# A change to a kernel

A Trainium2 kernel in raw Bass. Each change is traced through the code before it is run; then its result is given, and at the end why.

## The reference

~~~python
import numpy as np
import jax
import jax.numpy as jnp
def _softmax(x, axis=-1):
    return jax.nn.softmax(x, axis=axis)
def _gelu(x):
    return jax.nn.gelu(x, approximate=True)
def _silu(x):
    return jax.nn.silu(x)
def _sigmoid(x):
    return jax.nn.sigmoid(x)
def _layernorm(x, axis=-1, eps=1e-05):
    m = jnp.mean(x, axis=axis, keepdims=True)
    v = jnp.var(x, axis=axis, keepdims=True)
    return (x - m) / jnp.sqrt(v + eps)
def _scatter_add(tgt, idx, src, axis=0):
    return tgt.at[idx].add(src)
def _segment_sum(src, seg, n):
    return jax.ops.segment_sum(src, seg, n)
kernel_name = 'mk_adj_preln_d1_adj_r2_e39c36'
def setup_inputs(seed: int=0):
    np.random.seed(seed)
    _w = jnp.asarray
    def _rec_inputs():
        import jax
        import jax.numpy as jnp
        _gk = jax.random.key(seed)
        x = -0.0005207 + 1.001 * jax.random.normal(jax.random.fold_in(_gk, 1), (4096, 128), jnp.float32)
        _w = (1.0 + jnp.arange(4096, dtype=jnp.float32)) ** (-0.5)
        _w = _w / _w.mean()
        _pij = jnp.clip(0.00390625 * _w[:, None] * _w[None, :], 0.0, 1.0)
        _a = jax.random.uniform(jax.random.fold_in(_gk, 2), (4096, 4096)) < _pij
        adj = _a.astype(jnp.int32)
        return (x, adj)
    x, adj = _rec_inputs()
    def _L0_gnn_setup():
        import jax, jax.numpy as jnp
        import numpy as np
        ALPHA = 0.2
        NEG_INF = -9000000000000000.0
        key = jax.random.key(seed)
        k1, k2, k3, k4 = jax.random.split(key, 4)
        N, F_in, F_out = (4096, 128, 128)
        x = jax.random.normal(k1, (N, F_in), dtype=jnp.float32)
        adj = jax.random.randint(k2, (N, N), 0, 2, dtype=jnp.int32)
        W = jax.random.normal(k3, (F_in, F_out), dtype=jnp.float32) * (1.0 / np.sqrt(F_in))
        a = jax.random.normal(k4, (2 * F_out, 1), dtype=jnp.float32) * 0.05
        return {'x': x, 'adj': adj, 'W': W, 'a': a}
    _L0_gnn_all = _L0_gnn_setup()
    _L0_gnn_in = {k: v for k, v in _L0_gnn_all.items() if k in ('W', 'a')}
    del _L0_gnn_all
    return {'x': x, 'adj': adj, 'L0_gnn_W': _L0_gnn_in['W'], 'L0_gnn_a': _L0_gnn_in['a']}
def reference(x, adj, L0_gnn_W, L0_gnn_a):
    import jax
    import jax.numpy as jnp
    def _L0_gnn_ref(x, adj, W, a):
        import jax, jax.numpy as jnp
        import numpy as np
        ALPHA = 0.2
        NEG_INF = -9000000000000000.0
        h = x @ W
        F_out = h.shape[1]
        a1 = a[:F_out, 0]
        a2 = a[F_out:, 0]
        s1 = h @ a1
        s2 = h @ a2
        e = jax.nn.leaky_relu(s1[:, None] + s2[None, :], negative_slope=ALPHA)
        scores = jnp.where(adj > 0, e, NEG_INF)
        attention = jax.nn.softmax(scores, axis=1)
        h_prime = attention @ h
        return jax.nn.elu(h_prime)
    h = jnp.maximum(_layernorm(x, axis=-1), 0.0)
    x = x + _L0_gnn_ref(h, adj, L0_gnn_W, L0_gnn_a)
    return x
_drawn_inputs = setup_inputs
def setup_inputs(seed=0):
    import zlib
    import numpy as np
    out = dict(_drawn_inputs(seed))
    spreads = {}
    factors = {}
    for name, (base, spread) in spreads.items():
        noise = np.random.default_rng([zlib.crc32(name.encode()), seed]).standard_normal(out[name].shape)
        drawn = base * np.exp(spread * noise) if base else spread * noise
        out[name] = jnp.asarray(drawn.astype(out[name].dtype))
    for name, factor in factors.items():
        out[name] = (out[name] * factor).astype(out[name].dtype)
    return out
~~~

## The kernel

This version passes the check below. Parts that the changes do not touch are left out, as marked.

~~~python
import concourse.bass as bass
from concourse import mybir
from contextlib import ExitStack
def gat_kernel(nc: bass.Bass, x: bass.AP, adj: bass.AP, adjT: bass.AP, W: bass.AP, wT: bass.AP, a: bass.AP,
               out: bass.AP):
    import math
    fp32 = mybir.dt.float32
    fp16 = mybir.dt.float16
    bf16 = mybir.dt.bfloat16
    i32 = mybir.dt.int32
    ALU = mybir.AluOpType
    ACT = mybir.ActivationFunctionType
    AX = mybir.AxisListType
    P = 128
    N, F = x.shape
    T = N // P
    GT = 4
    G = T // GT
    CHUNK = (1, 1, 2, 2, 2)
    C = len(CHUNK)
    UNITS = ((0, 1), (1, 2), (2, 4), (4, 6), (6, 7), (7, 8))
    ST = 8
    S = T // ST
    SC = ST * P
    SH = SC // 2
    HB = ST // 2
    QB = ST // 4
    R = 16
    MR = 8
    WR = 8
    XN = 4
    D = F + 1
    S1, NS2, H0, H1 = 0, 1, 2, F + 2
    HC = F + 2
    HW = F + 3
    EPS = 1e-5
    SLOPE = 0.2
    NEG = -9000000000000000.0
    LIFT = 2.0 ** 96
    LOGTOP = 11 * math.log(2.0)
    LOGSCALE = 10 * math.log(2.0)
    TRUNC = 1.0 - 2.0 ** -11
    FP16_TOP = 65000.0
    GB = 2
    GB0 = 4
    LAST = 4
    WARM = 24
    EARLY = 4
    COPY_AT, ELU_AT, ADD_AT, OUT_AT = 5, (9, 11, 13, 15), 2, 20
    TINY = 2.0 ** -76
    MEAN = 2.0 ** -4
    TINY_BLOCK = T - LAST - 1
    SMAX = 3.75
    RUNNING = math.log(2.0)
    NORM2_MAX, NORM2_MIN = 7.5, 2.0 ** -8
    x_v = x.rearrange("(p t) f -> p t f", p=P)
# ... lines 57 to 59 left out
    with ctx:
        def sb(name, shape, dt=fp32):
            return ctx.enter_context(nc.sbuf_tensor(name, shape, dt))
        def sem(name):
            return ctx.enter_context(nc.semaphore(name))
        xs = sb("xs", [P, T, F])
        xm = sb("xm", [P, ST, F])
        ww = sb("ww", [P, HC])
        wT_sb = sb("wT_sb", [P, F])
        a_sb = sb("a_sb", [P, 2])
        ident = sb("ident", [P, P])
# ... lines 71 to 76 left out
        square = sb("square", [P, P])
        mean_rows = sb("mean_rows", [64, D], fp16)
        tiny = sb("tiny", [64, P], bf16)
        hs = sb("hs", [P, T, HW])
        norm2 = sb("norm2", [P, 1])
        low = sb("low", [P, 1])
        runmin = sb("runmin", [P, 1])
# ... lines 84 to 88 left out
        cqp = sb("cqp", [P, T, 2])
# ... lines 90 to 101 left out
        c_rows = en[0:T - ST, 0, :]
        scratch = nc.dram_tensor("c_scratch", [T - ST, P], fp32)
# ... lines 104 to 116 left out
        ps = ctx.enter_context(nc.psum_tensor("ps", [P, 8, 512], fp32))
# ... lines 118 to 121 left out
        w_in = sem("w_in")
# ... lines 123 to 126 left out
        ident_ready = sem("ident_ready")
        consts_ready = sem("consts_ready")
        wa_mm = sem("wa_mm")
        ww_ready = sem("ww_ready")
        norm_ready = sem("norm_ready")
        stats_step = sem("stats_step")
        var_ready = sem("var_ready")
        log_ready = sem("log_ready")
        rstd_ready = sem("rstd_ready")
        shift_ready = sem("shift_ready")
        xn_pool = sem("xn_pool")
        xn_dve = sem("xn_dve")
        xT_ready = sem("xT_ready")
        yT_ready = sem("yT_ready")
        h_mm = sem("h_mm")
        h_act = sem("h_act")
        h_dve = sem("h_dve")
        ysum_ready = sem("ysum_ready")
        mean_mm = sem("mean_mm")
        mean_hi = sem("mean_hi")
        mean_ready = sem("mean_ready")
        low_ready = sem("low_ready")
        low_turned = sem("low_turned")
        bias_ready = sem("bias_ready")
        dve_step = sem("dve_step")
        viol_ready = sem("viol_ready")
# ... lines 153 to 159 left out
        c_copied = sem("c_copied")
        rows_turned = sem("rows_turned")
        rows_ready = sem("rows_ready")
# ... lines 163 to 190 left out
        gen_probs = sem("gen_probs")
        gen_turned = sem("gen_turned")
        gen_copied = sem("gen_copied")
        gen_num = sem("gen_num")
        gen_min = sem("gen_min")
        gen_exp = sem("gen_exp")
        gen_res = sem("gen_res")
        gen_out = sem("gen_out")
        DVE_TILES = [1, 1, 1, 1, 1, 1, 1, 3]
        H_DVE = (6,)
        H_ACT = tuple(g for g in range(G) if g not in H_DVE)
        RUN_GROUPS = G // 2
        block = ctx.enter_context(nc.Block())
        def unit_of(g):
            return [a <= g < b for a, b in UNITS].index(True)
        def h_tiles(g):
            v = ps[:, 2 + 2 * (g % 2):4 + 2 * (g % 2), :].rearrange("p b (k c) -> p (b k) c", k=2)
            return hs[:, g * GT:(g + 1) * GT, 0:HC], v[:, :, 0:HC]
        def wait_h(eng, n):
            if any(g < n for g in H_ACT):
                eng.wait_ge(h_act, len([g for g in H_ACT if g < n]))
            if any(g < n for g in H_DVE):
                eng.wait_ge(h_dve, len([g for g in H_DVE if g < n]))
        def chosen(eng):
            eng.wait_ge(flag_ready, 1)
            return eng.value_load(flag[0:1, 0:1], min_val=0, max_val=1)
        @block.sync
        def _(sp):
            at = 0
            for c in range(C):
                b = slice(at * GT, (at + CHUNK[c]) * GT)
                sp.dma_start(xs[:, b, :], x_v[:, b, :]).then_inc(x_in[c], 16)
                at += CHUNK[c]
# ... lines 224 to 229 left out
            for half in range(2):
                sp.wait_ge(last_res, 2 * half + 2)
                t = (S - 1) * ST + half * HB
                sp.dma_start(out_v[:, t:t + HB, :], res[:, half * HB:(half + 1) * HB, :]).then_inc(last_out, 16)
            general = chosen(sp)
            sp.wait_ge(last_out, 32)
# ... lines 236 to 242 left out
        def _(pool):
            nc.gpsimd.memset(ident[:, :], 0.0).then_inc(ident_zero, 1)
            pool.wait_ge(ident_zero, 1)
            nc.gpsimd.affine_select(out=ident[:, :], in_=ident[:, :], compare_op=ALU.not_equal, fill=1.0,
                                    base=0, pattern=[[-1, P]], channel_multiplier=1).then_inc(ident_ready, 1)
            nc.gpsimd.memset(mean_rows[:, F:D], N * MEAN / 2)
            nc.gpsimd.memset(tiny[:, :], TINY / 32)
            nc.gpsimd.memset(hs[:, :, H1:HW], 1.0).then_inc(consts_ready, 1)
            nc.gpsimd.memset(acc[:, :, F], 1.0).then_inc(acc_free, 1)
            for g in range(G):
# ... lines 253 to 255 left out
                for k in range(GT - DVE_TILES[g]):
                    t = g * GT + k
                    last = nc.gpsimd.tensor_scalar(xn[:, g % XN, k, :], xs[:, t, :], rstd[:, t:t + 1],
                                                   shift[:, t:t + 1], ALU.mult, ALU.add)
                last.then_inc(xn_pool, 1)
            pool.wait_ge(rows_ready, 1)
            pool.dma_start(scratch[:, :], c_rows).then_inc(rows_out, 16)
            pool.wait_ge(rows_out, 16)
            pool.dma_start(cp[:, SC:N], scratch[:, :].rearrange("t q -> (t q)").partition_broadcast(P)).then_inc(c_in, 16)
            with pool.Fori(0, S - 1) as s:
# ... lines 266 to 268 left out
                pool.wait_ge(en_free, s + 1)
                pool.dma_start(out_v[:, bass.ds((s + 1) * ST - ST, ST), :], res[:, :, :]).then_inc(out_done, 16)
                pool.wait_ge(out_done, s * 16 + 16)
            pool.wait_ge(xm_ready, 1)
# ... lines 273 to 284 left out
        def _(pe):
            def turn(g):
                pe.wait_ge(xn_pool, g + 1)
                pe.wait_ge(xn_dve, g + 1)
                if g >= 2:
                    pe.wait_ge(yT_ready, g - 1)
                for k in range(GT):
                    last = nc.tensor.transpose(ps[:, g % 2, k * P:(k + 1) * P], xn[:, g % XN, k, :], ident[:, :])
                last.then_inc(xT_ready, 1)
            def c_wide(n):
                for k in range(GT):
                    last = nc.tensor.transpose(ps[:, 6 + n, k * P:(k + 1) * P],
                                               cqp[:, n * GT + k, 0:1].to_broadcast([P, P]), ident[:, :])
                last.then_inc(c_turned, 1)
            pe.wait_ge(ident_ready, 1)
            for k in range(WARM):
                nc.tensor.transpose(ps[:, 7, 0:P], ident[:, :], ident[:, :])
            pe.wait_ge(w_in, 32)
            pe.wait_ge(a_in, 16)
            nc.tensor.matmul(ps[:, 7, 0:2], wT_sb[:, :], a_sb[:, :], start=True, stop=True).then_inc(wa_mm, 1)
            turn(0)
            pe.wait_ge(ww_ready, 1)
            for g in range(G):
                if g + 1 < G:
                    turn(g + 1)
                pe.wait_ge(yT_ready, g + 1)
                if g >= 2:
                    wait_h(pe, g - 1)
                for k in range(GT):
                    last = nc.tensor.matmul(ps[:, 2 + 2 * (g % 2) + k // 2, (k % 2) * 256:(k % 2) * 256 + HC],
                                            yT[:, g % 2, k * P:(k + 1) * P], ww[:, :], start=True, stop=True)
                last.then_inc(h_mm, 1)
                if g == 2:
                    pe.wait_ge(cq_ready, 1)
                    c_wide(0)
                    c_wide(1)
                if g == 5:
                    pe.wait_ge(low_ready, 1)
                    pe.wait_ge(c_copied, 1)
                    nc.tensor.transpose(ps[:, 6, 0:P], low[:, :].to_broadcast([P, P]), ident[:, :]).then_inc(low_turned, 1)
            def products(s, first, jb, banks):
                if banks[0] == 0:
                    if first:
                        pe.wait_ge(g_lo, jb + 1)
                    if first and jb == TINY_BLOCK:
                        pe.wait_ge(mean_ready, 1)
                    if jb == T - 1:
                        pe.wait_ge(w_half, s + 1)
                    else:
                        pe.wait_ge(w_ready, s * T + (jb + 1))
                if banks[0] == HB and jb == T - 1:
                    pe.wait_ge(w_ready, s * T + T)
                for i in banks:
                    hi = w16[jb % WR][:, i * P:(i + 1) * P, 1]
                    lo = w16[jb % WR][:, i * P:(i + 1) * P, 0]
                    nc.tensor.matmul(ps[:, i, 0:2 * D], hi, gs[:, jb, :], start=(jb == 0), stop=False)
                    if jb == TINY_BLOCK:
                        nc.tensor.matmul(ps[:, i, 0:D], tiny[:, :], mean_rows[:, :], start=False, stop=False)
                    last = nc.tensor.matmul(ps[:, i, 0:D], lo, gs[:, jb, 0:D], start=False, stop=(jb == T - 1))
                if jb == T - 1:
                    last.then_inc(acc_done, 1)
                elif banks[-1] == ST - 1:
                    last.then_inc(w_used, 1)
            def quarters(s, first):
                for quarter in range(4):
                    for jb in range(T - LAST, T):
                        products(s, first, jb, range(quarter * QB, (quarter + 1) * QB))
            pe.wait_ge(c_copied, 2)
            pe.wait_ge(consts_ready, 1)
            wait_h(pe, G - 1)
            for jb in range(GB):
                products(0, True, jb, range(0, HB))
            pe.wait_ge(ysum_ready, 1)
            pe.wait_ge(bias_ready, 1)
            nc.tensor.matmul(ps[:, 6, 0:F], square[:, :], ww[:, H0:H1], start=True, stop=True).then_inc(mean_mm, 1)
            pe.wait_ge(cq_ready, 2)
            nc.tensor.transpose(ps[0:T - ST, 7, 0:P], cqp[:, ST:T, 0], ident[:, :]).then_inc(rows_turned, 1)
            for jb in range(GB, GB0):
                products(0, True, jb, range(0, HB))
            wait_h(pe, G)
            for jb in range(GB0):
                products(0, True, jb, range(HB, HB + 2))
            pe.wait_ge(mean_ready, 1)
            pe.wait_ge(rows_ready, 1)
            for jb in range(GB0):
                products(0, True, jb, range(HB + 2, ST))
            for jb in range(GB0, T - LAST, GB):
                for half in range(2):
                    for k in range(GB):
                        products(0, True, jb + k, range(half * HB, (half + 1) * HB))
            quarters(0, True)
            with pe.Fori(1, S) as s:
                for jb in range(0, T - LAST, GB):
                    for half in range(2):
                        if jb == 0:
                            pe.wait_ge(acc_ready, (s - 1) * 2 + (half + 1))
                        for k in range(GB):
                            products(s, False, jb + k, range(half * HB, (half + 1) * HB))
                quarters(s, False)
            pe.wait_ge(viol_ready, 1)
            pe.wait_ge(acc_ready, (S - 1) * 2 + 1)
            nc.tensor.transpose(ps[0:1, 0, 0:P], viol[:, 0:1], ident[:, :]).then_inc(viol_turned, 1)
            general = chosen(pe)
            with pe.If(general == 1):
                pe.wait_ge(acc_ready, (S - 1) * 2 + 4)
                pe.wait_ge(exp_ready, S - 1 + 4)
                with pe.Fori(0, T) as t:
                    pe.wait_ge(gen_col, t + 1)
                    nc.tensor.matmul(ps[:, 0, 0:P], square[:, :], ident[:, :], start=True, stop=True).then_inc(gen_row, 1)
                with pe.Fori(0, T) as t:
                    pe.wait_ge(gen_probs, t + 1)
                    for g in range(G):
                        for k in range(GT):
                            last = nc.tensor.transpose(ps[:, 0, k * P:(k + 1) * P], scores_t[:, g * GT + k, :],
                                                       ident[:, :])
                        last.then_inc(gen_turned, 1)
                        pe.wait_ge(gen_copied, t * G + (g + 1))
                        for k in range(GT):
                            j = g * GT + k
                            last = nc.tensor.matmul(ps[:, 1, 0:F], probs_T[:, k * P:(k + 1) * P], hs[:, j, H0:H1],
                                                    start=(j == 0), stop=(j == T - 1))
                    last.then_inc(gen_num, 1)
        @block.scalar
        def _(act):
            nc.scalar.preload_act_table_set("natural_log_exp_and_others")
            act.dma_start(a_sb[:, :], a).then_inc(a_in, 16)
            act.dma_start(wT_sb[:, :], wT).then_inc(w_in, 16)
            act.dma_start(ww[:, H0:H1], W).then_inc(w_in, 16)
            def deviations(u):
                act.wait_ge(var_ready, u + 1)
                b = slice(UNITS[u][0] * GT, UNITS[u][1] * GT)
                nc.scalar.activation(logv[:, b], mv[:, b, 1], ACT.Ln, bias=EPS).then_inc(log_ready, 1)
                act.wait_ge(log_ready, u + 1)
                nc.scalar.activation(rstd[:, b], logv[:, b], ACT.Exp, scale=-0.5).then_inc(rstd_ready, 1)
            def rectify(g):
                act.wait_ge(xT_ready, g + 1)
                if g >= 2:
                    act.wait_ge(h_mm, g - 1)
                nc.scalar.activation(yT[:, g % 2, :], ps[:, g % 2, :], ACT.Relu,
                                     accum_out=ysum[:, g:g + 1]).then_inc(yT_ready, 1)
            def read_h(g):
                act.wait_ge(h_mm, g + 1)
                to, of = h_tiles(g)
                nc.scalar.copy(to, of).then_inc(h_act, 1)
            def factors(b):
                nc.scalar.activation(cqf[:, b, :], hs[:, b, S1:NS2 + 1], ACT.Exp, bias=LOGTOP,
                                     scale=1.0 - SLOPE).then_inc(cq_exp, 1)
            def g_high(t):
                act.wait_ge(v_ready, 1 if t < RUN_GROUPS * GT else 2)
                nc.scalar.activation(gs[:, t, 0:D], hs[:, t, H0:HW], ACT.Copy, scale=vf[:, t:t + 1]).then_inc(g_hi, 1)
            def sanitise(s, jb, first):
                act.wait_ge(adj_in[jb % R], 16 * (s * (T // R) + (jb // R + 1)))
                if not (first and jb < MR):
                    act.wait_ge(w_ready, s * T + (jb - MR + 1))
                if jb == T - 1:
                    nc.scalar.activation(mask[:, jb % MR, 0:SH], ring[:, jb % R, 0:SH], ACT.Relu,
                                         scale=LIFT).then_inc(mask_half, 1)
                    nc.scalar.activation(mask[:, jb % MR, SH:SC], ring[:, jb % R, SH:SC], ACT.Relu,
                                         scale=LIFT).then_inc(mask_ready, 1)
                else:
                    nc.scalar.activation(mask[:, jb % MR, :], ring[:, jb % R, :], ACT.Relu,
                                         scale=LIFT).then_inc(mask_ready, 1)
            deviations(0)
            act.wait_ge(w_in, 32)
            nc.scalar.activation(square[:, :], wT_sb[:, :], ACT.Square, accum_out=norm2[:, :]).then_inc(norm_ready, 1)
            deviations(1)
            rectify(0)
            deviations(2)
            rectify(1)
            read_h(0)
            read_h(1)
            act.wait_ge(h_act, 2)
            factors(slice(0, ST))
            rectify(2)
            deviations(3)
            rectify(3)
            read_h(2)
            deviations(4)
            sanitise(0, 0, True)
            rectify(4)
            deviations(5)
            read_h(3)
            rectify(5)
            sanitise(0, 1, True)
            read_h(4)
            rectify(6)
            read_h(5)
            act.wait_ge(bias_ready, 1)
            nc.scalar.activation(vf[:, 0:RUN_GROUPS * GT], hs[:, 0:RUN_GROUPS * GT, NS2], ACT.Exp, bias=bias_v[:, :],
                                 scale=-1.0).then_inc(v_ready, 1)
            rectify(7)
            act.wait_ge(consts_ready, 1)
            g_high(0)
            g_high(1)
            sanitise(0, 2, True)
            read_h(7)
            act.wait_ge(h_act, len(H_ACT))
            act.wait_ge(h_dve, len(H_DVE))
            factors(slice(ST, T))
            nc.scalar.activation(vf[:, RUN_GROUPS * GT:T], hs[:, RUN_GROUPS * GT:T, NS2], ACT.Exp, bias=bias_v[:, :],
                                 scale=-1.0).then_inc(v_ready, 1)
            g_high(2)
            g_high(3)
            sanitise(0, 3, True)
            g_high(4)
            act.wait_ge(mean_mm, 1)
            nc.scalar.mul(mean_rows[:, 0:F], ps[0:64, 6, 0:F], MEAN).then_inc(mean_hi, 1)
            act.wait_ge(rows_turned, 1)
            nc.scalar.copy(c_rows, ps[0:T - ST, 7, 0:P]).then_inc(rows_ready, 1)
            def copy_high(s):
                act.wait_ge(acc_free, s + 1)
                for half in range(2):
                    act.wait_ge(acc_done, s * 4 + (2 * half + 2))
                    b = half * HB
                    nc.scalar.copy(acc[:, b:b + HB, :], ps[:, b:b + HB, 0:D]).then_inc(hi_copied, 1)
            def elu_part(s, part):
                if part == 0:
                    act.wait_ge(rt_ready, s + 1)
                    act.wait_ge(en_free, s)
                if part == 2:
                    act.wait_ge(exp_ready, s + 1)
                for b in range((part % 2) * HB, (part % 2 + 1) * HB):
                    if part < 2:
                        last = nc.scalar.activation(en[:, b, :], acc[:, b, 0:F], ACT.Exp, scale=rt[:, b:b + 1])
                    else:
                        last = nc.scalar.activation(acc[:, b, 0:F], acc[:, b, 0:F], ACT.Relu, scale=rt[:, b:b + 1])
                if part == 1:
                    last.then_inc(exp_ready, 1)
                if part == 3:
                    last.then_inc(relu_ready, 1)
            def masks(s, first):
                for jb in range(T):
                    if not first or jb >= EARLY:
                        sanitise(s, jb, first)
                    if first and EARLY <= jb < T - 1:
                        g_high(jb + 1)
                    if jb == COPY_AT and not first:
                        copy_high(s - 1)
                    if not first and jb in ELU_AT:
                        elu_part(s - 1, ELU_AT.index(jb))
            masks(0, True)
            with act.Fori(1, S) as s:
                masks(s, False)
            nc.scalar.activation(xm[:, :, :], xs[:, (S - 1) * ST:T, :], ACT.Identity, bias=-1.0).then_inc(xm_ready, 1)
            act.wait_ge(acc_free, S)
            act.wait_ge(en_free, S - 1)
            for k in range(4 + 1):
                if k < 4:
                    b = slice(k * QB, (k + 1) * QB)
                    act.wait_ge(acc_done, (S - 1) * 4 + k + 1)
                    nc.scalar.copy(acc[:, b, :], ps[:, b, 0:D]).then_inc(hi_copied, 1)
                if k >= 1:
                    act.wait_ge(rt_ready, (S - 1) + k)
                    for b in range((k - 1) * QB, k * QB):
                        last = nc.scalar.activation(en[:, b, :], acc[:, b, 0:F], ACT.Exp, scale=rt[:, b:b + 1])
                    last.then_inc(exp_ready, 1)
            general = chosen(act)
            with act.If(general == 1):
                with act.Fori(0, T) as t:
                    act.wait_ge(gen_scores, t + 1)
                    nc.scalar.activation(scores, scores, ACT.Exp, bias=neg_max, accum_out=den).then_inc(gen_probs, 1)
                    for g in range(G):
                        act.wait_ge(gen_turned, t * G + (g + 1))
                        nc.scalar.copy(probs_T, ps[:, 0, :]).then_inc(gen_copied, 1)
                    act.wait_ge(gen_min, t + 1)
                    nc.scalar.activation(g_en, g_en, ACT.Exp).then_inc(gen_exp, 1)
        @block.vector
        def _(dve):
            steps = [0]
            def step(ins):
                steps[0] += 1
                ins.then_inc(dve_step, 1)
                dve.wait_ge(dve_step, steps[0])
            first_of = [sum(CHUNK[:c]) for c in range(C)]
            def moments(g):
                if g in first_of:
                    dve.wait_ge(x_in[first_of.index(g)], 16)
                for t in range(g * GT, (g + 1) * GT):
                    nc.vector.bn_stats(bst[:, t, :], xs[:, t, :]).then_inc(stats_step, 1)
            def aggregate(u):
                dve.wait_ge(stats_step, UNITS[u][1] * GT)
                for t in range(UNITS[u][0] * GT, UNITS[u][1] * GT):
                    last = nc.vector.bn_aggr(mv[:, t, :], bst[:, t, :])
                last.then_inc(var_ready, 1)
            def shifts(u):
                b = slice(UNITS[u][0] * GT, UNITS[u][1] * GT)
                dve.wait_ge(rstd_ready, u + 1)
                nc.vector.scalar_tensor_tensor(shift[:, b], mv[:, b, 0], -1.0, rstd[:, b], ALU.mult,
                                               ALU.mult).then_inc(shift_ready, 1)
            def normalise(g):
                dve.wait_ge(rstd_ready, unit_of(g) + 1)
                if g >= XN:
                    dve.wait_ge(xT_ready, g - XN + 1)
                for k in range(GT - DVE_TILES[g], GT):
                    t = g * GT + k
                    last = nc.vector.tensor_scalar(xn[:, g % XN, k, :], xs[:, t, :], mv[:, t, 0:1],
                                                   rstd[:, t:t + 1], ALU.subtract, ALU.mult)
                last.then_inc(xn_dve, 1)
            def c_copy(n):
                dve.wait_ge(c_turned, n + 1)
                nc.vector.tensor_copy(cp[:, n * SH:(n + 1) * SH], ps[:, 6 + n, :]).then_inc(c_copied, 1)
            def split(n, b):
                dve.wait_ge(cq_exp, n)
                nc.vector.tensor_scalar(cqp16[:, b, :, 1], cqf[:, b, :], FP16_TOP, TRUNC, ALU.min,
                                        ALU.mult).then_inc(cq_hi, 1)
                dve.wait_ge(cq_hi, n)
                nc.vector.scalar_tensor_tensor(cqp16[:, b, :, 0], cqf[:, b, :], FP16_TOP, cqp16[:, b, :, 1], ALU.min,
                                               ALU.subtract).then_inc(cq_ready, 1)
# ... lines 593 to 599 left out
            dve.wait_ge(wa_mm, 1)
            nc.vector.tensor_copy(ww[:, S1:S1 + 1], ps[:, 7, 0:1])
            nc.vector.tensor_scalar(ww[:, NS2:NS2 + 1], ps[:, 7, 1:2], -1.0, None, ALU.mult).then_inc(ww_ready, 1)
            shifts(1)
            normalise(1)
            moments(3)
            aggregate(2)
            moments(4)
            shifts(2)
            normalise(2)
            moments(5)
            normalise(3)
            aggregate(3)
            split(1, slice(0, ST))
            moments(6)
            shifts(3)
            normalise(4)
            aggregate(4)
            moments(7)
            shifts(4)
            normalise(5)
            aggregate(5)
            normalise(6)
            c_copy(0)
            shifts(5)
            normalise(G - 1)
            wait_h(dve, RUN_GROUPS)
            nc.vector.tensor_reduce(low[:, :], hs[:, 0:RUN_GROUPS * GT, NS2], AX.X, ALU.min).then_inc(low_ready, 1)
            c_copy(1)
            dve.wait_ge(low_turned, 1)
            step(nc.vector.tensor_reduce(runmin[:, :], ps[:, 6, 0:P], AX.X, ALU.min))
            nc.vector.tensor_scalar(bias_v[:, :], runmin[:, :], LOGSCALE, None, ALU.add).then_inc(bias_ready, 1)
            def weights(s, jb, first):
                if first and jb == 0:
                    dve.wait_ge(c_copied, 2)
                if first and jb == WR - 3:
                    dve.wait_ge(xT_ready, G)
                if first and jb == WR - 1:
                    dve.wait_ge(h_mm, G)
                if not first and jb == 0:
                    dve.wait_ge(c_in, 16)
                if jb < T - 1:
                    dve.wait_ge(mask_ready, s * T + (jb + 1))
                if jb >= WR:
                    dve.wait_ge(w_used, s * (T - 1) + (jb - WR + 1))
                elif not first and jb < WR - 1:
                    dve.wait_ge(w_used, (s - 1) * (T - 1) + (T - WR + jb + 1))
                elif not first:
                    dve.wait_ge(acc_done, s * 4)
                if jb == T - 1:
                    dve.wait_ge(mask_half, s + 1)
                    nc.vector.scalar_tensor_tensor(
                        w[:, jb % WR, 0:SH], cp[:, bass.ds(s * SC, SH)], cqp[:, jb, 1:2],
                        mask[:, jb % MR, 0:SH], ALU.max, ALU.min).then_inc(w_half, 1)
                    dve.wait_ge(mask_ready, s * T + T)
                    nc.vector.scalar_tensor_tensor(
                        w[:, jb % WR, SH:SC], cp[:, bass.ds(s * SC + SH, SH)], cqp[:, jb, 1:2],
                        mask[:, jb % MR, SH:SC], ALU.max, ALU.min).then_inc(w_ready, 1)
                else:
                    nc.vector.scalar_tensor_tensor(
                        w[:, jb % WR, :], cp[:, bass.ds(s * SC, SC)], cqp[:, jb, 1:2],
                        mask[:, jb % MR, :], ALU.max, ALU.min).then_inc(w_ready, 1)
            def g_low(t):
                dve.wait_ge(g_hi, t + 1)
                nc.vector.scalar_tensor_tensor(gs[:, t, D:2 * D], hs[:, t, H0:HW], vf[:, t:t + 1], gs[:, t, 0:D],
                                               ALU.mult, ALU.subtract).then_inc(g_lo, 1)
            def read_h(g):
                dve.wait_ge(h_mm, g + 1)
                to, of = h_tiles(g)
                nc.vector.tensor_copy(to, of).then_inc(h_dve, 1)
            weights(0, 0, True)
            read_h(6)
            g_low(0)
            weights(0, 1, True)
            g_low(1)
            dve.wait_ge(yT_ready, G)
            step(nc.vector.reduce_sum(ysum[:, G:G + 1], ysum[:, 0:G], AX.X))
            nc.vector.tensor_copy(square[:, :], ysum[:, G:G + 1].to_broadcast([P, P])).then_inc(ysum_ready, 1)
            split(2, slice(ST, T))
            for jb in range(2, GB0):
                weights(0, jb, True)
                g_low(jb)
            dve.wait_ge(mean_hi, 1)
            nc.vector.scalar_tensor_tensor(mean_rows[32:64, 0:F], ps[32:64, 6, 0:F], MEAN, mean_rows[32:64, 0:F],
                                           ALU.mult, ALU.subtract).then_inc(mean_ready, 1)
            for jb in range(GB0, T):
                weights(0, jb, True)
                g_low(jb)
            def add_low(s):
                for half in range(2):
                    dve.wait_ge(hi_copied, s * 2 + (half + 1))
                    b = slice(half * HB, (half + 1) * HB)
                    nc.vector.tensor_tensor(acc[:, b, :], acc[:, b, :], ps[:, b, D:2 * D], ALU.add).then_inc(acc_ready, 1)
            with dve.Fori(1, S) as s:
                for jb in range(T):
                    weights(s, jb, False)
                    if jb == ADD_AT:
                        add_low(s - 1)
# ... lines 698 to 700 left out
                    if jb == OUT_AT:
                        dve.wait_ge(relu_ready, s)
                        nc.vector.scalar_tensor_tensor(en[:, :, :], en[:, :, :], -1.0, acc[:, :, 0:F], ALU.add,
                                                       ALU.min).then_inc(acc_free, 1)
                        dve.wait_ge(acc_free, s + 1)
                        dve.sem_inc(elu_ready, 1)
            dve.wait_ge(norm_ready, 1)
            nc.vector.tensor_reduce(ext[:, 0:1], hs[:, :, S1:NS2 + 1], AX.XY, ALU.max)
            nc.vector.tensor_reduce(ext[:, 1:2], hs[:, :, NS2], AX.X, ALU.min)
# ... lines 710 to 713 left out
            step(nc.vector.scalar_tensor_tensor(viol[:, 5:6], runmin[:, :], -RUNNING, ext[:, 1:2], ALU.add, ALU.subtract))
            nc.vector.reduce_max(viol[:, 0:1], viol[:, 1:6], AX.X).then_inc(viol_ready, 1)
            for k in range(4 + 1):
                if k < 4:
# ... lines 718 to 726 left out
                    for i in range(k * QB, (k + 1) * QB):
                        last = nc.vector.tensor_scalar(res[:, i, :], acc[:, i, 0:F], rt[:, i:i + 1], 0.0,
                                                       ALU.mult, ALU.max)
                    last.then_inc(last_relu, 1)
                if k >= 1:
                    b = slice((k - 1) * QB, k * QB)
# ... lines 733 to 740 left out
            with dve.If(general == 1):
                dve.wait_ge(acc_done, S * 4)
                dve.wait_ge(last_out, 32)
                dve.wait_ge(mean_mm, 1)
                with dve.Fori(0, T) as t:
                    nc.vector.tensor_scalar(square[:, :], hs[:, bass.ds(t, 1), NS2].to_broadcast([P, P]), -1.0, None,
# ... lines 747 to 751 left out
                STEPS = 8
                def row_tile(t, first):
                    done = [0]
                    def gstep(ins):
                        done[0] += 1
                        ins.then_inc(gen_step, 1)
                        dve.wait_ge(gen_step, t * STEPS + done[0])
# ... lines 759 to 770 left out
                    gstep(nc.vector.tensor_scalar(g_hp, ps[:, 1, 0:F], g_cols[:, 3:4], None, ALU.mult))
                    nc.vector.tensor_scalar(g_en, g_hp, 0.0, None, ALU.min).then_inc(gen_min, 1)
                    dve.wait_ge(gen_exp, t + 1)
                    gstep(nc.vector.tensor_scalar(g_hp, g_hp, 0.0, -1.0, ALU.max, ALU.add))
# ... lines 775 to 781 left out
def kernel(x, adj, L0_gnn_W, L0_gnn_a):
# ... lines 783 to 797 left out
    args = [nc.dram_tensor(f"in_{n}", v.shape, _mybir.dt.from_np(v.dtype), kind="ExternalInput").ap()
            for n, v in arrays.items()]
    args.append(nc.dram_tensor("out", x.shape, _mybir.dt.float32, kind="ExternalOutput").ap())
# ... lines 801 to 804 left out
~~~

## The check

Each version is built for the chip and then run in the instruction-level simulator with its race detector on. The run must end, and the outputs must be finite and agree with the reference within bounds. A version can fail by a data race, a semaphore race, a deadlock, NaN or inf, wrong values, a read of memory that it has not written, or a refusal by the build. The simulator fills memory that was never written with NaN and refuses most reads of bytes that still belong to an earlier tile.

## Change 1, to the kernel above

~~~diff
--- before.py
+++ after.py
@@ -43,8 +43,11 @@
     FP16_TOP = 65000.0
     GB = 2
     GB0 = 4
+    LOW_AT = 4
     LAST = 4
-    WARM = 24
+    LAST0 = 2
+    WARM = 30
+    WARM_TURN = (6, 14, 10)
     EARLY = 4
     COPY_AT, ELU_AT, ADD_AT, OUT_AT = 5, (9, 11, 13, 15), 2, 20
     TINY = 2.0 ** -76
@@ -140,7 +143,6 @@
         yT_ready = sem("yT_ready")
         h_mm = sem("h_mm")
         h_act = sem("h_act")
-        h_dve = sem("h_dve")
         ysum_ready = sem("ysum_ready")
         mean_mm = sem("mean_mm")
         mean_hi = sem("mean_hi")
@@ -197,20 +199,14 @@
         gen_res = sem("gen_res")
         gen_out = sem("gen_out")
         DVE_TILES = [1, 1, 1, 1, 1, 1, 1, 3]
-        H_DVE = (6,)
-        H_ACT = tuple(g for g in range(G) if g not in H_DVE)
-        RUN_GROUPS = G // 2
+        RUN_GROUPS = 3
+        EARLY_BANKS, LATE_BANKS = (0, 1, 6, 7), ((2, 3), (4, 5))
         block = ctx.enter_context(nc.Block())
         def unit_of(g):
             return [a <= g < b for a, b in UNITS].index(True)
         def h_tiles(g):
-            v = ps[:, 2 + 2 * (g % 2):4 + 2 * (g % 2), :].rearrange("p b (k c) -> p (b k) c", k=2)
-            return hs[:, g * GT:(g + 1) * GT, 0:HC], v[:, :, 0:HC]
-        def wait_h(eng, n):
-            if any(g < n for g in H_ACT):
-                eng.wait_ge(h_act, len([g for g in H_ACT if g < n]))
-            if any(g < n for g in H_DVE):
-                eng.wait_ge(h_dve, len([g for g in H_DVE if g < n]))
+            v = ps[:, 2 + 2 * (g % 2):4 + 2 * (g % 2), 0:2 * HC].rearrange("p b (k c) -> p b k c", k=2)
+            return hs[:, g * GT:(g + 1) * GT, 0:HC].rearrange("p (b k) c -> p b k c", k=2), v
         def chosen(eng):
             eng.wait_ge(flag_ready, 1)
             return eng.value_load(flag[0:1, 0:1], min_val=0, max_val=1)
@@ -299,30 +295,40 @@
             pe.wait_ge(ident_ready, 1)
             for k in range(WARM):
                 nc.tensor.transpose(ps[:, 7, 0:P], ident[:, :], ident[:, :])
+            def keep_warm(n):
+                for _ in range(n):
+                    nc.tensor.matmul(ps[:, 6, 0:P], tiny[:, :], tiny[:, :], start=True, stop=True)
             pe.wait_ge(w_in, 32)
             pe.wait_ge(a_in, 16)
             nc.tensor.matmul(ps[:, 7, 0:2], wT_sb[:, :], a_sb[:, :], start=True, stop=True).then_inc(wa_mm, 1)
+            pe.wait_ge(consts_ready, 1)
+            keep_warm(WARM_TURN[0])
             turn(0)
+            keep_warm(WARM_TURN[1])
             pe.wait_ge(ww_ready, 1)
             for g in range(G):
                 if g + 1 < G:
                     turn(g + 1)
                 pe.wait_ge(yT_ready, g + 1)
                 if g >= 2:
-                    wait_h(pe, g - 1)
+                    pe.wait_ge(h_act, g - 1)
+                if g == LOW_AT + 2:
+                    pe.wait_ge(bias_ready, 1)
                 for k in range(GT):
-                    last = nc.tensor.matmul(ps[:, 2 + 2 * (g % 2) + k // 2, (k % 2) * 256:(k % 2) * 256 + HC],
+                    last = nc.tensor.matmul(ps[:, 2 + 2 * (g % 2) + k // 2, (k % 2) * HC:(k % 2 + 1) * HC],
                                             yT[:, g % 2, k * P:(k + 1) * P], ww[:, :], start=True, stop=True)
                 last.then_inc(h_mm, 1)
+                if g == 1:
+                    keep_warm(WARM_TURN[2])
                 if g == 2:
                     pe.wait_ge(cq_ready, 1)
                     c_wide(0)
                     c_wide(1)
-                if g == 5:
+                if g == LOW_AT:
                     pe.wait_ge(low_ready, 1)
-                    pe.wait_ge(c_copied, 1)
-                    nc.tensor.transpose(ps[:, 6, 0:P], low[:, :].to_broadcast([P, P]), ident[:, :]).then_inc(low_turned, 1)
-            def products(s, first, jb, banks):
+                    nc.tensor.transpose(ps[:, 3 + 2 * (LOW_AT % 2), 512 - P:512], low[:, :].to_broadcast([P, P]),
+                                        ident[:, :]).then_inc(low_turned, 1)
+            def products(s, first, jb, banks, ends=False):
                 if banks[0] == 0:
                     if first:
                         pe.wait_ge(g_lo, jb + 1)
@@ -343,35 +349,33 @@
                     last = nc.tensor.matmul(ps[:, i, 0:D], lo, gs[:, jb, 0:D], start=False, stop=(jb == T - 1))
                 if jb == T - 1:
                     last.then_inc(acc_done, 1)
-                elif banks[-1] == ST - 1:
+                elif ends:
                     last.then_inc(w_used, 1)
             def quarters(s, first):
                 for quarter in range(4):
-                    for jb in range(T - LAST, T):
-                        products(s, first, jb, range(quarter * QB, (quarter + 1) * QB))
+                    for jb in range(T - (LAST0 if first else LAST), T):
+                        products(s, first, jb, range(quarter * QB, (quarter + 1) * QB), quarter == 3)
             pe.wait_ge(c_copied, 2)
-            pe.wait_ge(consts_ready, 1)
-            wait_h(pe, G - 1)
+            pe.wait_ge(yT_ready, G)
             for jb in range(GB):
-                products(0, True, jb, range(0, HB))
+                products(0, True, jb, EARLY_BANKS)
+            pe.wait_ge(h_act, G)
             pe.wait_ge(ysum_ready, 1)
-            pe.wait_ge(bias_ready, 1)
-            nc.tensor.matmul(ps[:, 6, 0:F], square[:, :], ww[:, H0:H1], start=True, stop=True).then_inc(mean_mm, 1)
+            nc.tensor.matmul(ps[:, 4, 0:F], square[:, :], ww[:, H0:H1], start=True, stop=True).then_inc(mean_mm, 1)
             pe.wait_ge(cq_ready, 2)
-            nc.tensor.transpose(ps[0:T - ST, 7, 0:P], cqp[:, ST:T, 0], ident[:, :]).then_inc(rows_turned, 1)
+            nc.tensor.transpose(ps[0:T - ST, 5, 0:P], cqp[:, ST:T, 0], ident[:, :]).then_inc(rows_turned, 1)
             for jb in range(GB, GB0):
-                products(0, True, jb, range(0, HB))
-            wait_h(pe, G)
+                products(0, True, jb, EARLY_BANKS)
             for jb in range(GB0):
-                products(0, True, jb, range(HB, HB + 2))
+                products(0, True, jb, LATE_BANKS[0])
             pe.wait_ge(mean_ready, 1)
             pe.wait_ge(rows_ready, 1)
             for jb in range(GB0):
-                products(0, True, jb, range(HB + 2, ST))
-            for jb in range(GB0, T - LAST, GB):
+                products(0, True, jb, LATE_BANKS[1], True)
+            for jb in range(GB0, T - LAST0, GB):
                 for half in range(2):
                     for k in range(GB):
-                        products(0, True, jb + k, range(half * HB, (half + 1) * HB))
+                        products(0, True, jb + k, range(half * HB, (half + 1) * HB), half == 1)
             quarters(0, True)
             with pe.Fori(1, S) as s:
                 for jb in range(0, T - LAST, GB):
@@ -379,7 +383,7 @@
                         if jb == 0:
                             pe.wait_ge(acc_ready, (s - 1) * 2 + (half + 1))
                         for k in range(GB):
-                            products(s, False, jb + k, range(half * HB, (half + 1) * HB))
+                            products(s, False, jb + k, range(half * HB, (half + 1) * HB), half == 1)
                 quarters(s, False)
             pe.wait_ge(viol_ready, 1)
             pe.wait_ge(acc_ready, (S - 1) * 2 + 1)
@@ -445,42 +449,42 @@
                     nc.scalar.activation(mask[:, jb % MR, :], ring[:, jb % R, :], ACT.Relu,
                                          scale=LIFT).then_inc(mask_ready, 1)
             deviations(0)
-            act.wait_ge(w_in, 32)
-            nc.scalar.activation(square[:, :], wT_sb[:, :], ACT.Square, accum_out=norm2[:, :]).then_inc(norm_ready, 1)
             deviations(1)
             rectify(0)
             deviations(2)
             rectify(1)
+            act.wait_ge(w_in, 32)
+            nc.scalar.activation(square[:, :], wT_sb[:, :], ACT.Square, accum_out=norm2[:, :]).then_inc(norm_ready, 1)
             read_h(0)
+            deviations(3)
             read_h(1)
             act.wait_ge(h_act, 2)
             factors(slice(0, ST))
             rectify(2)
-            deviations(3)
+            deviations(4)
             rectify(3)
             read_h(2)
-            deviations(4)
+            deviations(5)
+            rectify(4)
             sanitise(0, 0, True)
-            rectify(4)
-            deviations(5)
+            rectify(5)
             read_h(3)
-            rectify(5)
+            rectify(6)
             sanitise(0, 1, True)
-            read_h(4)
-            rectify(6)
-            read_h(5)
+            rectify(7)
             act.wait_ge(bias_ready, 1)
             nc.scalar.activation(vf[:, 0:RUN_GROUPS * GT], hs[:, 0:RUN_GROUPS * GT, NS2], ACT.Exp, bias=bias_v[:, :],
                                  scale=-1.0).then_inc(v_ready, 1)
-            rectify(7)
             act.wait_ge(consts_ready, 1)
             g_high(0)
+            read_h(4)
             g_high(1)
+            read_h(5)
+            read_h(6)
+            read_h(7)
+            act.wait_ge(h_act, G)
+            factors(slice(ST, T))
             sanitise(0, 2, True)
-            read_h(7)
-            act.wait_ge(h_act, len(H_ACT))
-            act.wait_ge(h_dve, len(H_DVE))
-            factors(slice(ST, T))
             nc.scalar.activation(vf[:, RUN_GROUPS * GT:T], hs[:, RUN_GROUPS * GT:T, NS2], ACT.Exp, bias=bias_v[:, :],
                                  scale=-1.0).then_inc(v_ready, 1)
             g_high(2)
@@ -488,9 +492,9 @@
             sanitise(0, 3, True)
             g_high(4)
             act.wait_ge(mean_mm, 1)
-            nc.scalar.mul(mean_rows[:, 0:F], ps[0:64, 6, 0:F], MEAN).then_inc(mean_hi, 1)
+            nc.scalar.mul(mean_rows[:, 0:F], ps[0:64, 4, 0:F], MEAN).then_inc(mean_hi, 1)
             act.wait_ge(rows_turned, 1)
-            nc.scalar.copy(c_rows, ps[0:T - ST, 7, 0:P]).then_inc(rows_ready, 1)
+            nc.scalar.copy(c_rows, ps[0:T - ST, 5, 0:P]).then_inc(rows_ready, 1)
             def copy_high(s):
                 act.wait_ge(acc_free, s + 1)
                 for half in range(2):
@@ -610,24 +614,24 @@
             moments(5)
             normalise(3)
             aggregate(3)
-            split(1, slice(0, ST))
             moments(6)
             shifts(3)
             normalise(4)
             aggregate(4)
+            split(1, slice(0, ST))
             moments(7)
             shifts(4)
             normalise(5)
             aggregate(5)
             normalise(6)
-            c_copy(0)
             shifts(5)
             normalise(G - 1)
-            wait_h(dve, RUN_GROUPS)
+            dve.wait_ge(h_act, RUN_GROUPS)
             nc.vector.tensor_reduce(low[:, :], hs[:, 0:RUN_GROUPS * GT, NS2], AX.X, ALU.min).then_inc(low_ready, 1)
+            c_copy(0)
             c_copy(1)
             dve.wait_ge(low_turned, 1)
-            step(nc.vector.tensor_reduce(runmin[:, :], ps[:, 6, 0:P], AX.X, ALU.min))
+            step(nc.vector.tensor_reduce(runmin[:, :], ps[:, 3 + 2 * (LOW_AT % 2), 512 - P:512], AX.X, ALU.min))
             nc.vector.tensor_scalar(bias_v[:, :], runmin[:, :], LOGSCALE, None, ALU.add).then_inc(bias_ready, 1)
             def weights(s, jb, first):
                 if first and jb == 0:
@@ -663,14 +667,9 @@
                 dve.wait_ge(g_hi, t + 1)
                 nc.vector.scalar_tensor_tensor(gs[:, t, D:2 * D], hs[:, t, H0:HW], vf[:, t:t + 1], gs[:, t, 0:D],
                                                ALU.mult, ALU.subtract).then_inc(g_lo, 1)
-            def read_h(g):
-                dve.wait_ge(h_mm, g + 1)
-                to, of = h_tiles(g)
-                nc.vector.tensor_copy(to, of).then_inc(h_dve, 1)
             weights(0, 0, True)
-            read_h(6)
+            weights(0, 1, True)
             g_low(0)
-            weights(0, 1, True)
             g_low(1)
             dve.wait_ge(yT_ready, G)
             step(nc.vector.reduce_sum(ysum[:, G:G + 1], ysum[:, 0:G], AX.X))
@@ -680,7 +679,7 @@
                 weights(0, jb, True)
                 g_low(jb)
             dve.wait_ge(mean_hi, 1)
-            nc.vector.scalar_tensor_tensor(mean_rows[32:64, 0:F], ps[32:64, 6, 0:F], MEAN, mean_rows[32:64, 0:F],
+            nc.vector.scalar_tensor_tensor(mean_rows[32:64, 0:F], ps[32:64, 4, 0:F], MEAN, mean_rows[32:64, 0:F],
                                            ALU.mult, ALU.subtract).then_inc(mean_ready, 1)
             for jb in range(GB0, T):
                 weights(0, jb, True)
~~~

### Trace

1. Diff in order.
 - Constants: `LOW_AT`, `LAST0`, `WARM`, `WARM_TURN`. `h_dve`, `H_DVE` and `wait_h` go. `RUN_GROUPS` goes 4 to 3; `EARLY_BANKS`/`LATE_BANKS` are new.
 - `h_tiles`: column pitch 256 to `HC`=130, now 4-D.
 - PE: `keep_warm` matmuls from `tiny` into bank 6; earlier `consts_ready`; waits on `h_act`. The `low` transpose moves from bank 6 at g=5 to bank 3, columns 384:512, at g=4.
 - `products` gets `ends`. The first four blocks run over banks 0,1,6,7, then 2,3, then 4,5. The mean moves to bank 4, the rows to bank 5.
 - ACT: `deviations`, `rectify`, `read_h` and `sanitise` are reordered, and `read_h(6)` is new.
 - DVE: `split(1)`, `c_copy(0)` and `weights(0,1)` move; `read_h(6)` goes; `runmin` and mean reads change banks.

2. `keep_warm`: does `tiny` exist by then? Pool writes `tiny`, then `memset(hs[:, :, H1:HW], 1.0).then_inc(consts_ready, 1)`. Each Q7 core takes its own share in order, and the increment needs all eight, so `tiny` has landed. PE waits `consts_ready` before the first `keep_warm`. Operands [64,128] by [64,128] give [128,128], one bank, start=True. Bank 6 has no reader before `c_wide(0)`, issued at g=2 after the last `keep_warm` at g=1; TensorE matmuls complete in program order, and `c_wide` overwrites. The `wa` result sits in bank 7, untouched until `c_wide(1)`, behind `ww_ready`.

3. h layout. Matmuls write columns 0:130 and 130:260 of each of two banks. `h_tiles` reads `0:2 * HC` split as k=2 by 130, shape [P,2,2,130]. The `hs` side splits four tiles as (b k), also [P,2,2,130]; tile order b*2+k matches bank k//2, half k%2. Partition plus three free dims fits the 4-D operand form. The second start=True clears bits, not data, and each group is one matmul.

4. Bank 3 with `low`. At g=4, h occupies banks 2,3 columns 0:260; the transpose takes 384:512, so there is no overlap. Might ACT read bank 3 during the PE write or the DVE read? `read_h(4)` stands after `act.wait_ge(bias_ready, 1)`, and `bias_ready` follows `low_turned` and the stepped `runmin` reduction, so both accesses are over. Might PE overwrite the region before DVE reads it? g=5 uses banks 4,5; g=6 has `if g == LOW_AT + 2: pe.wait_ge(bias_ready, 1)`. The PSUM page of the Trainium skill wants two engines kept apart by bank and quadrant; these waits do that.

5. Deadlock walk, early part. DVE `shifts(3)` needs `rstd_ready` 4, from `deviations(3)` on ACT after `read_h(0)`, which needs h_mm 1. g=0 needs turn(1) and yT 1, both available. `deviations(3)` needs `var_ready` 4, and `aggregate(3)` precedes `shifts(3)`. `split(1)` needs `cq_exp` 1: ACT `read_h(1)` needs h_mm 2, then turn(2) with xn_dve 3, already produced. PE g=2 waits `cq_ready` 1 from `split(1)`, whose inputs need h_mm 2 only. `deviations(4)` needs var 5, made before `split(1)`.

6. Middle part. `low_ready` needs `shifts(5)`, hence `deviations(5)`, which follows `read_h(2)` (h_mm 3), and `aggregate(5)`. `normalise(7)` needs xT 4. PE at g=4 waits for it after h_mm 5, turn(5) done. ACT meanwhile can run `rectify(5)` (xT 6, h_mm 4), then `read_h(3)`. `rectify(6)` needs turn(6), issued at g=5 after the low transpose. `rectify(7)` needs h_mm 6 and xT 8; turn(7) comes at g=6 ahead of the waits h_act 5 and `bias_ready`. `bias_ready` needs `c_copy(0)`, `c_copy(1)` and `low_turned`, all issued by g=4. Then ACT passes, `read_h(4)` gives h_act 5, and g=6 runs. `read_h(5)` gives 6, so g=7 runs; `read_h(6)` and `(7)` meet h_mm 7 and 8. No cycle.

7. Same-engine reads on ACT. `vf[:, 0:12]` reads `hs` tiles 0..11, the last by `read_h(2)`, yet ACT's own wait was h_act 2. Is the third unordered? DVE raises `low_ready` only after `dve.wait_ge(h_act, RUN_GROUPS)`, that is 3, and `bias_ready` follows it; the chain covers it. The second `vf` and `factors(slice(ST, T))` stand after `act.wait_ge(h_act, G)`.

8. `square`: ACT now writes it after `rectify(1)`. DVE rewrites it after `yT_ready` 8, from a later ACT instruction on a strict FIFO, with a stepped sum between. The old write cannot land later.

9. First products. jb=0,1 on banks 0,1,6,7: `yT_ready` 8 frees 0,1 and `c_copied` 2 frees 6,7. `banks[0]==0`, so `g_lo` and `w_ready` are waited. `g_lo` 2 needs `weights(0,1)` (mask 2, sanitised before `rectify(7)`) and g_hi 2, none depending on PE products. Then `h_act` 8 frees 2..5 for the mean in bank 4, rows in bank 5 and products in 2,3. Banks 4,5 follow `mean_ready` and `rows_ready`. ACT's mean read precedes DVE's through `mean_hi`. `split(2)` needs `cq_exp` 2, now placed before `sanitise(0,2)`; no loop.

10. Counts, s=0. `ends`: jb 0..3 in `LATE_BANKS[1]` give 4; jb 4..29 give 26; jb 30 in quarter 3 gives 1; total 31 = T-1. Each increment follows all eight banks of its slot. `acc_done` gets 4 at jb=31. `TINY_BLOCK`=27 lies in the middle loop and visits every bank once. s≥1: half==1 for jb 0..27, quarter 3 for 28..30, again 31. `weights(1,6)` waits 31 and `weights(1,7)` waits `acc_done` 4, both reached. `start=(jb == 0)` opens each bank once.

11. Values. `runmin` over 1536 rows instead of 2048 only moves the bias. The guard `runmin - RUNNING - ext` allows ln 2; s2 has spread of roughly 0.4, so the minimum moves by a fraction of that, and otherwise the general path takes over. `bias_v` and the `viol` check use the same `runmin`.

12. Buffer aliasing and Pool's `xn` waits lie in left-out lines. The printed guards `xT_ready` at jb=5 and `h_mm` at jb=7 are unchanged, and slots 0..4 had none.

13. Weighing: no fault was found. The riskiest new access is the `low` transpose sharing bank 3 with live h of group 4. It is closed by `act.wait_ge(bias_ready, 1)` before `read_h(4)` and by the PE wait at `LOW_AT + 2`. Residual risk lies in unseen aliases. The forecast is a pass.

Verdict before the run: it passes the check (chance of passing: 87 in 100).

### Result

The version passed the check. It also gave the right result on a Trainium2 chip.

## Why change 1 passed

A near version failed with a data race:

~~~text
PsumBankConflict: PSUM bank conflict (core 0): DVE READ(ps) and the earlier PE WRITE(ps) both use PSUM bank 7, partitions 0-31, and nothing orders them: the earlier instruction is PE instruction #51 and engine DVE is only synchronized with PE instructions through #31.
Prior Instruction I-451 :  PE Matmult out=[dt.float32@ps_set+3712:[[4096, 128], [1, 128]]] in=[dt.bfloat16@tiny_set:[[128, 64], [1, 128]], dt.bfloat16@tiny_set:[[128, 64], [1, 128]]] start_tensor_calc=True stop_tensor_calc=True tile_size=(64, 128) tile_position=(0, 0) 
Current Instruction I-2495 : DVE TensorCopy wait:S[wa_mm]>=1 out=[dt.float32@ww_set:[[130, 128], [1, 1]]] in=[dt.float32@ps_set+3584:[[4096, 128], [1, 1]]] 
~~~

From that version to this one:

~~~diff
--- before.py
+++ after.py
@@ -298,5 +298,5 @@
             def keep_warm(n):
                 for _ in range(n):
-                    nc.tensor.matmul(ps[:, 7, 128:256], tiny[:, :], tiny[:, :], start=True, stop=True)
+                    nc.tensor.matmul(ps[:, 6, 0:P], tiny[:, :], tiny[:, :], start=True, stop=True)
             pe.wait_ge(w_in, 32)
             pe.wait_ge(a_in, 16)
~~~

The easiest break is the fill work that PE now does while DVE still has to read `ps[:, 7, 0:1]` and `ps[:, 7, 1:2]` into `ww`. DVE waits only for `wa_mm`, and `keep_warm(WARM_TURN[0])` and `keep_warm(WARM_TURN[1])` are issued after that matmul and before `pe.wait_ge(ww_ready, 1)`. They hold because they write `ps[:, 6, 0:P]`. In bank 6 the next write after the last fill is PE's own `c_wide(0)`, and DVE reads the bank only after `c_turned`. Bank 7 is next written by `c_wide(1)`, behind `ww_ready`.

The near version wrote `ps[:, 7, 128:256]`. Its message names that pair: the PE write at offset 3712 and the DVE `TensorCopy` at 3584, which is 7*512, so the columns are disjoint but the bank is the same. The wait covers PE through #31, which fits 30 `WARM` transposes plus the `wa_mm` matmul. #51 likely belongs to the second fill, after 6 fills and 4 transposes. The rule comes from the message and from the Trainium skill's PSUM page: order engines by bank and quadrant, not by address. That page records real collisions at disjoint columns; the near version on a chip is not run.

The trace in hindsight. The forecast was right. Step 2 decided it: it put the `wa` result in bank 7, "untouched until `c_wide(1)`, behind `ww_ready`", with the fills in bank 6. Step 4 closed the `low` transpose in bank 3 with `bias_ready`, and step 10's totals recount to 31 for both s=0 and later strips.

Step 12's "slots 0..4 had none" is loose: slot 0 has `if first and jb == 0: dve.wait_ge(c_copied, 2)`, before the first read of `cp`. Whether it also guards an alias of the slot lies in left-out lines. The change leaves that wait as it was.

Step 11's "roughly 0.4" is an estimate, and its fallback rests partly on left-out lines; step 12's aliases and Pool's `xn` waits are also unprinted. The pass shows no fault from these for the checked inputs, and the chip run gave the right result too; neither confirms the 0.4 itself.

To carry over. When filler matmuls are added between a PSUM result and the wait that shows it was read, check that their target bank differs from the bank still being read; disjoint columns of the same bank and quadrant do not separate two engines.
